# A change to a kernel

A Trainium2 kernel in raw Bass. Each change is traced through the code before it is run; then its result is given, and at the end why.

## The inputs

From the reference program:

~~~python
kernel_name = 'mk_seq_postln_d1_jaxref_r8_5db0ee'
~~~

The reference program's inputs, by name, type and shape:

~~~text
L0_attn_x: float32 [1, 2048, 128]
L0_attn_Wd_q_w: float32 [128, 64]
L0_attn_Wd_q_b: float32 [64]
L0_attn_Wu_q_w: float32 [64, 128]
L0_attn_Wu_q_b: float32 [128]
L0_attn_Wq_r_w: float32 [64, 128]
L0_attn_Wq_r_b: float32 [128]
L0_attn_Wk_r_w: float32 [128, 128]
L0_attn_Wk_r_b: float32 [128]
L0_attn_Wd_kv_w: float32 [128, 64]
L0_attn_Wd_kv_b: float32 [64]
L0_attn_Wu_k_w: float32 [64, 128]
L0_attn_Wu_k_b: float32 [128]
L0_attn_Wu_v_w: float32 [64, 128]
L0_attn_Wu_v_b: float32 [128]
L0_attn_Wo_w: float32 [128, 128]
L0_attn_Wo_b: float32 [128]
L0_ffn_weight: float32 [128, 128]
L0_ffn_bias: float32 [128]
~~~

## The kernel

This version passes the check below. Parts that the changes do not touch are left out, as marked.

~~~python
from contextlib import ExitStack
import numpy as np
import concourse.bass as bass
from concourse import mybir
ALU = mybir.AluOpType
ACT = mybir.ActivationFunctionType
AX = mybir.AxisListType
F32 = mybir.dt.float32
BF16 = mybir.dt.bfloat16
U32 = mybir.dt.uint32
I32 = mybir.dt.int32
P = 128
S = 2048
D = 128
H = 16
HD = D // H
DL = 64
QC = 512
NC = S // QC
QT = QC // P
KC = S // QC
HQ = 4
QROWS = HQ * HD
NQ = H // HQ
KB = S // P
NPART = 3
KROWS = NPART * NPART * HD
MROWS = NPART
VW = 32
STEPS = NQ * KB
LEAD = 4
FILLS = STEPS * HQ
PAIRS = FILLS // 2
BLK = 32
NB = D // BLK
FP6_MAX = 7.5
EPS_Q = 1e-30
EPS_LN = 1e-5
INV_TEMP = 1.0 / float(np.sqrt(H + DL + DL))
E0, R0, PVB, MISC = 0, 2, 6, 7
FIRST_PAIRS = 2 * (KB + LEAD)
ROUNDS = [("q", 0)] + [("k", n) for n in range(NC)] + [("q", n) for n in range(1, NC)]
DVE_ROUNDS = 1 + NC
ROPE_BANKS = ((E0, E0 + 1, PVB), (R0, R0 + 1, R0 + 2))
LAT_BANKS = (R0 + 3, MISC)
MISC_STEP = {"out0": 1, "oT": 4, "wo": 7, "max0": 12, "out1": 17, "max1": 28, "out2": 33, "xT": 39, "ffn": 42,
             "max2": 44, "out3": 49, "max3": 60}
MISC_USE = {name: n for n, name in enumerate(MISC_STEP)}
MISC_FIRST = 2
MISC_N = len(MISC_STEP)
FREE = FILLS - HQ * (KB + LEAD)
START = 2
QUANT_AT = (15, 16, 17, 19, 20, 22, 23, 25, 28, 29, 31, 32, 35)
QUANT_STEPS = len(QUANT_AT)
NEWTON = 12
RSQRT_MAGIC = float(0x5F3759DF)
NORM_GAP = 3
CHAIN_STEPS = NQ + 4 + 4 + 2 + (QUANT_STEPS - 1) + 4 + 4 + 2
TAIL_USE = {"out0": 0, "oT": 1, "wo": 2, "xT": 3, "ffn": 4}
def misc_before(c, name):
    if isinstance(c, int) and c == NC:
        return MISC_FIRST + MISC_N * NC - 1 + TAIL_USE[name]
    return MISC_FIRST + MISC_N * c + MISC_USE[name]
def tiles(ap):
    return ap.rearrange("p (t d) -> p t d", t=QT)
def spread(col, n):
    return col.unsqueeze(2).to_broadcast([P, n, BLK])
class Chain:
    def __init__(self, eng, semaphore, first=0):
        self.eng, self.sem, self.base, self.k = eng, semaphore, first, 0
    def did(self, ins):
        ins.then_inc(self.sem, 1)
        self.k += 1
    def need(self):
        self.eng.wait_ge(self.sem, self.base + self.k)
def build(nc, xT, x_rows, w_down, w_latent, w_kr, bias_cols, wv_bias, wo, wo_bias, w_ffn, ffn_bias,
          cosT, sinT, ones_rows, ident_in, out):
    nc.disable_value_cache = True
    q_parts = nc.dram_tensor("q_parts", (NC * NPART, P, QC), BF16, kind="Internal").ap()
    k_parts = nc.dram_tensor("k_parts", (NC * NPART, P, QC), BF16, kind="Internal").ap()
    with ExitStack() as ctx:
        def sb(name, shape, dt):
            return ctx.enter_context(nc.sbuf_tensor(name, shape, dt))
        def sem(name):
            return ctx.enter_context(nc.semaphore(name))
        KS = sb("KS", [P, NQ, NC, HQ, QC], BF16)
        QS = sb("QS", [P, NQ, HQ, QC], BF16)
        VS = sb("VS", [P, KB, H, VW], F32)
        probs = sb("probs", [P, 2, HQ, QC], F32)
        xT_sb = sb("xT_sb", [P, S], F32)
        lat = sb("lat", [P, S], F32)
        wd_sb = sb("wd_sb", [P, P], F32)
        wl_sb = sb("wl_sb", [P, 3, P], F32)
        wkr_sb = sb("wkr_sb", [P, 2, P], F32)
        bc_sb = sb("bc_sb", [P, 7], F32)
        bv_sb = sb("bv_sb", [1, P], F32)
        ones_row = sb("ones_row", [1, P], F32)
        wo_sb = sb("wo_sb", [P, P], F32)
        brow_sb = sb("brow_sb", [P, 2, P], F32)
        wf_sb = sb("wf_sb", [P, P], F32)
        wfT = sb("wfT", [P, P], F32)
        ident = sb("ident", [P, P], F32)
        identb = sb("identb", [P, P], BF16)
        work = sb("work", [P, 11, QC], F32)
        kq_bf = sb("kq_bf", [P, 2, NPART, QC], BF16)
# ... lines 106 to 122 left out
        blkinv = sb("blkinv", [P, QT * NB], F32)
        cos_sb = probs[:, 0, :, :].rearrange("p a b -> p (a b)")
        sin_sb = probs[:, 1, :, :].rearrange("p a b -> p (a b)")
        outT, o_rows, oT2, xres, r1, x1, qt_buf, qe_buf, qr_buf, xd, y = [work[:, i, :] for i in range(11)]
        xdT = oT2
        ps = ctx.enter_context(nc.psum_tensor("ps", [P, 8, QC], F32))
        down_loaded = sem("down_loaded")
        w_loaded = sem("w_loaded")
        x_loaded = [sem(f"x_loaded{i}") for i in range(NC)]
        table_loaded = [sem(f"table_loaded{i}") for i in range(NC)]
        wf_loaded = sem("wf_loaded")
        late_loaded = sem("late_loaded")
        consts_set = sem("consts_set")
        identb_set = sem("identb_set")
        lat_full = sem("lat_full")
        lat_ready = sem("lat_ready")
        proj_full = sem("proj_full")
        proj_used = sem("proj_used")
        rope_step = sem("rope_step")
        rope_in = sem("rope_in")
# ... lines 143 to 145 left out
        rest1 = sem("rest1")
        part2 = sem("part2")
        part3 = sem("part3")
        stored = sem("stored")
        v_full = sem("v_full")
        v_ready = sem("v_ready")
        wq_ready = sem("wq_ready")
        ones_loaded = sem("ones_loaded")
        k0_loaded = [sem(f"k0_loaded{i}") for i in range(NC)]
        k_loaded = [sem(f"k_loaded{i}") for i in range(NQ)]
        q_loaded = [sem(f"q_loaded{i}") for i in range(NQ)]
        max_loaded = [sem(f"max_loaded{i}") for i in range(NQ)]
        e_full = sem("e_full")
# ... lines 159 to 165 left out
        misc_full = sem("misc_full")
        misc_used = sem("misc_used")
# ... lines 168 to 175 left out
        y_stored = sem("y_stored")
        def bank(i):
            return ps[:, i, :]
        def exp_ring(c, n):
            free = n - FREE
            if isinstance(c, int) and free >= 2:
                return E0 + free % (PVB - E0), PVB - E0
            return E0 + n % 2, 2
        def first_pair(p):
            if p < 2 * KB:
                kc, a = divmod(p, KB // 2)
                return (2 * a, kc), (2 * a + 1, kc)
            mstep, half = divmod(p - 2 * KB, 2)
            return (mstep, 2 * half), (mstep, 2 * half + 1)
        misc_bf = ps[:, MISC, :].bitcast(BF16)[:, 0:P]
        sums = ps[:, MISC, :].rearrange("p (t i w) -> p t i w", t=QT, i=HQ)
        with nc.Block() as block:
            @block.sync
            def _(sp):
                def load_table(s):
                    cols = slice(s * QC, (s + 1) * QC)
                    for table, src in ((cos_sb, cosT), (sin_sb, sinT)):
                        sp.dma_start(table[:, cols], src[:, cols]).then_inc(table_loaded[s], 16)
                def load_x(s):
                    cols = slice(s * QC, (s + 1) * QC)
                    sp.dma_start(xT_sb[:, cols], xT[:, cols]).then_inc(x_loaded[s], 16)
                for dst, src in ((wd_sb[:], w_down), (bc_sb[:], bias_cols)):
                    sp.dma_start(dst, src).then_inc(down_loaded, 16)
                load_x(0)
                for dst, src in ((wl_sb[:], w_latent), (wkr_sb[:], w_kr)):
                    sp.dma_start(dst, src).then_inc(w_loaded, 16)
                load_table(0)
                sp.dma_start(wf_sb[:], w_ffn).then_inc(wf_loaded, 16)
                for s in range(1, NC):
                    load_x(s)
                    load_table(s)
                for dst, src in ((bv_sb[:], wv_bias), (ident[:], ident_in), (wo_sb[:], wo),
                                 (brow_sb[:, 0, :], wo_bias.partition_broadcast(P)),
                                 (brow_sb[:, 1, :], ffn_bias.partition_broadcast(P))):
                    sp.dma_start(dst, src).then_inc(late_loaded, 16)
                sp.dma_start(KS[KROWS:KROWS + MROWS].rearrange("p n c h s -> p (n c h) s"),
                             ones_rows.unsqueeze(1).to_broadcast([MROWS, H * NC, QC])).then_inc(ones_loaded, 16)
                def load_q(chunk, quad):
                    src = q_parts[bass.ds(chunk * NPART, NPART), quad * QROWS:(quad + 1) * QROWS, :]
                    for i in range(NPART):
                        rows = slice(i * NPART * HD, (i + 1) * NPART * HD)
                        sp.dma_start(QS[rows, quad, :, :].rearrange("p h s -> p (h s)"),
                                     src.rearrange("j (d h) s -> j d (h s)", h=HQ)).then_inc(q_loaded[quad], 16)
                def load_k(quad, s, signal):
                    for i in range(NPART):
                        rows = slice(i * NPART * HD, (i + 1) * NPART * HD)
                        src = k_parts[s * NPART + i, quad * QROWS:(quad + 1) * QROWS, :]
                        src = src.rearrange("(d h) s -> d (h s)", h=HQ).unsqueeze(0)
                        sp.dma_start(KS[rows, quad, s, :, :].rearrange("p h s -> p (h s)"),
                                     src.to_broadcast([NPART, HD, HQ * QC])).then_inc(signal, 16)
                for n, (which, s) in enumerate(ROUNDS):
                    dst = (k_parts if which == "k" else q_parts)[s * NPART:(s + 1) * NPART].rearrange("i p s -> p i s")
                    sp.wait_ge(part3, n + 1)
                    sp.dma_start(dst, kq_bf[:, n % 2, :, :]).then_inc(stored, 16)
                    sp.wait_ge(stored, 16 * (n + 1))
                    if n == 0:
# ... lines 237 to 245 left out
                def store_max(quad, misc_uses):
                    sp.wait_ge(misc_used, misc_uses)
                    rows = mT[0:NPART * HQ * QT, :]
                    dst = QS[KROWS:KROWS + NPART, quad, :, :].rearrange("i h (t q) -> i (h t) q", t=QT)
                    sp.dma_start(dst, rows).then_inc(max_loaded[quad], 16)
                store_max(0, MISC_FIRST)
                def store_y(c):
                    sp.wait_ge(y_ready, QT * (c + 1))
                    dst = out[bass.ds(c * QC, QC), :].rearrange("(t p) d -> p t d", p=P)
                    sp.dma_start(dst, tiles(y)).then_inc(y_stored, 16)
                def chunk_steps(c, last):
                    for quad in range(NQ):
                        if not (last and quad == NQ - 1):
                            store_max((quad + 1) % NQ, misc_before(c, f"max{quad}") + 1)
                        if quad == 0:
                            src = x_rows[bass.ds(c * QC, QC), :].rearrange("(t p) d -> p t d", p=P)
                            sp.dma_start(tiles(xres), src).then_inc(xres_loaded, 16)
                        if not last:
                            sp.wait_ge(e_full, FILLS * c + KB * HQ * (quad + 1))
                            load_q(c + 1, quad)
                        if quad == 2:
                            store_y(c)
# ... lines 268 to 273 left out
            def _(pe):
                def latents(s):
                    pe.wait_ge(x_loaded[s], 16)
                    if s >= 2:
                        pe.wait_ge(lat_ready, s - 1)
                    pe.matmul(bank(LAT_BANKS[s % 2]), wd_sb[:], xT_sb[:, s * QC:(s + 1) * QC],
                              start=True, stop=True).then_inc(lat_full, 1)
                def project(n):
                    which, s = ROUNDS[n]
                    cols = slice(s * QC, (s + 1) * QC)
                    if n > DVE_ROUNDS:
                        banks = ROPE_BANKS[0]
                        pe.wait_ge(rope_in, 3 * (n - DVE_ROUNDS))
                    elif n == DVE_ROUNDS:
                        banks = ROPE_BANKS[0]
                        pe.wait_ge(proj_used, n)
                    else:
                        banks = ROPE_BANKS[n % 2]
                        if n >= 2:
                            pe.wait_ge(proj_used, n - 1)
                    pe.wait_ge(lat_ready, s + 1)
                    if which == "k":
                        pe.matmul(bank(banks[0]), wkr_sb[:, 0, :], xT_sb[:, cols], start=True, stop=True)
                        pe.matmul(bank(banks[1]), wkr_sb[:, 1, :], xT_sb[:, cols], start=True, stop=True)
                        mm = pe.matmul(bank(banks[2]), wl_sb[DL:P, 0, :], lat[DL:P, cols], start=True, stop=True)
                    else:
                        pe.matmul(bank(banks[0]), wl_sb[0:DL, 1, :], lat[0:DL, cols], start=True, stop=True)
                        pe.matmul(bank(banks[1]), wl_sb[0:DL, 2, :], lat[0:DL, cols], start=True, stop=True)
                        mm = pe.matmul(bank(banks[2]), wl_sb[0:DL, 0, :], lat[0:DL, cols], start=True, stop=True)
                    mm.then_inc(proj_full, 1)
                def values(g):
                    if g == 0:
                        pe.wait_ge(lat_ready, NC)
                        pe.wait_ge(late_loaded, 16 * 5)
                    else:
                        pe.wait_ge(v_ready, g)
                    for t in range(QT):
                        kb = g * QT + t
                        pe.matmul(ps[:, MISC, t * P:(t + 1) * P], ones_row[:], bv_sb[:], start=True, stop=False)
                        mm = pe.matmul(ps[:, MISC, t * P:(t + 1) * P], lat[DL:P, kb * P:(kb + 1) * P],
                                       wl_sb[DL:P, 1, :], start=False, stop=True)
                    mm.then_inc(v_full, 1)
                pe.wait_ge(down_loaded, 16 * 2)
                latents(0)
                pe.wait_ge(w_loaded, 16 * 2)
                project(0)
                for s in range(NC):
                    if s:
                        latents(s)
                    project(1 + s)
                def max_fill(fill, quad, mstep, kc):
                    head, qt = divmod(mstep, QT)
                    mm = pe.matmul(bank(R0 + fill % 4), QS[0:KROWS, quad, head, qt * P:(qt + 1) * P],
                              KS[0:KROWS, quad, kc, head, :],
                              start=True, stop=True)
                    if fill % 2:
                        mm.then_inc(r_full, 1)
                def max_parts(splits):
                    pe.wait_ge(m_split, splits)
                    pe.transpose(misc_bf, mparts[:], identb[:]).then_inc(misc_full, 1)
                pe.wait_ge(proj_used, NC)
                pe.wait_ge(lat_ready, NC)
                pe.wait_ge(q_loaded[0], 16 * NPART)
                pe.wait_ge(consts_set, 7)
                for p in range(FIRST_PAIRS):
                    if p < 2 * KB and p % (KB // 2) == 0:
                        pe.wait_ge(k0_loaded[p // (KB // 2)], 16 * NPART)
                    if p == 2 * KB:
                        pe.wait_ge(k_loaded[1], 16 * NPART * NC)
                        pe.wait_ge(q_loaded[1], 16 * NPART)
                    if p >= 2:
                        pe.wait_ge(r_used, p - 1)
                    for i, (mstep, kc) in enumerate(first_pair(p)):
                        max_fill(2 * p + i, p // (2 * KB), mstep, kc)
                    if p in (0, 2, 4, 6):
                        values(p // 2)
                    if p in (3, 12, 20):
                        project(DVE_ROUNDS + (3, 12, 20).index(p))
                    if p == 8:
                        pe.wait_ge(v_ready, KB // QT)
                        pe.wait_ge(wq_ready, 1)
                        pe.transpose(ps[:, MISC, 0:P], wf_sb[:], ident[:]).then_inc(misc_full, 1)
                    if p == 2 * KB + 3:
                        pe.wait_ge(identb_set, 1)
                        pe.wait_ge(misc_used, 1)
                        max_parts(4)
                for quad in range(2, NQ):
                    pe.wait_ge(k_loaded[quad], 16 * NPART * NC)
                pe.wait_ge(ones_loaded, 16)
                pe.wait_ge(rope_in, 3 * (len(ROUNDS) - DVE_ROUNDS))
                def misc_job(c, name, splits=None):
                    pe.wait_ge(misc_used, misc_before(c, name))
                    if name.startswith("max"):
                        max_parts(splits)
                    elif name.startswith("out"):
                        pe.wait_ge(out_evac, START + NQ * c + int(name[3]))
                        for t in range(QT):
                            mm = pe.transpose(ps[:, MISC, t * P:(t + 1) * P], outT[:, t * P:(t + 1) * P], ident[:])
                        mm.then_inc(misc_full, 1)
                    elif name in ("oT", "xT"):
                        if name == "xT":
                            pe.wait_ge(xd_ready, c + 1)
                        rows = o_rows if name == "oT" else xd
                        for t in range(QT):
                            mm = pe.transpose(ps[:, MISC, t * P:(t + 1) * P], rows[:, t * P:(t + 1) * P], ident[:])
                        mm.then_inc(misc_full, 1)
                    else:
                        lhs, rhs = (oT2, wo_sb) if name == "wo" else (xdT, wfT)
                        for t in range(QT):
                            cols = slice(t * P, (t + 1) * P)
                            mm = pe.matmul(ps[:, MISC, cols], lhs[:, cols], rhs[:], start=True, stop=True)
                        mm.then_inc(misc_full, 1)
                def product_v(c, j, half):
                    quad, kb = divmod(j, KB)
                    cols = slice(half * QC // 2, (half + 1) * QC // 2) if kb else slice(0, QC)
                    if kb == 0 and half == 1:
                        return
                    if half == 0:
                        pe.wait_ge(e_used, START + FILLS * c + HQ * (j + 1))
                        if kb == 0:
                            pe.wait_ge(out_evac, START + NQ * c + quad)
                    for i in range(HQ):
                        mm = pe.matmul(ps[VW * i:VW * (i + 1), PVB, cols], VS[:, kb, quad * HQ + i, :],
                                       probs[:, j % 2, i, cols], start=(kb == 0), stop=(kb == KB - 1 and half == 1))
                    if kb == 0 or half == 1:
                        mm.then_inc(pv_done, 1)
                def exp_fill(c, j, i):
                    quad, kb = divmod(j, KB)
                    n, kc = HQ * j + i, kb // QT
                    pe.wait_ge(e_used, START + FILLS * c + n + 1 - exp_ring(c, n)[1])
                    pe.matmul(bank(exp_ring(c, n)[0]), KS[0:KROWS + MROWS, quad, kc, i, (kb % QT) * P:(kb % QT + 1) * P],
                              QS[0:KROWS + MROWS, quad, i, :], start=True, stop=True).then_inc(e_full, 1)
                def chunk_steps(c, last):
                    for j in range(STEPS):
                        quad, kb = divmod(j, KB)
                        ahead, mstep = divmod(j + KB + LEAD, KB)
                        with_max = not last or ahead < NQ
                        if last and HQ * j == FREE:
                            pe.wait_ge(r_used, FIRST_PAIRS + PAIRS * c + FREE // 2)
                        if kb == 0:
                            pe.wait_ge(max_loaded[quad], 16 * (c + 1))
                        if with_max and mstep == 0:
                            pe.wait_ge(q_loaded[ahead % NQ], 16 * NPART * (c + 1 + ahead // NQ))
                        for half in range(2):
                            exp_fill(c, j, 2 * half)
                            if with_max:
                                p = 2 * j + half
                                pe.wait_ge(r_used, FIRST_PAIRS + PAIRS * c + p - 1)
                                max_fill(2 * p, ahead % NQ, mstep, 2 * half)
                                max_fill(2 * p + 1, ahead % NQ, mstep, 2 * half + 1)
                            exp_fill(c, j, 2 * half + 1)
                            if j >= 1:
                                product_v(c, j - 1, half)
                        for name, step in MISC_STEP.items():
                            unit = int(name[3]) if name.startswith("max") else 0
                            if step == j and not (last and name.startswith("max") and unit == NQ - 1):
                                misc_job(c, name, 4 * (NQ * c + unit + 2))
                    for half in range(2):
                        product_v(c, STEPS - 1, half)
                pe.wait_ge(consts_set, 7)
                pe.wait_ge(v_ready, KB // QT)
                with pe.Fori(0, NC - 1) as c:
                    chunk_steps(c, False)
                chunk_steps(NC - 1, True)
                for name in TAIL_USE:
                    misc_job(NC, name)
            @block.scalar
            def _(act):
                def latents(s):
                    act.wait_ge(lat_full, s + 1)
                    act.activation(lat[:, s * QC:(s + 1) * QC], bank(LAT_BANKS[s % 2]), ACT.Identity,
                                   bias=bc_sb[:, 0:1]).then_inc(lat_ready, 1)
                def first_part(n):
                    act.wait_ge(qk_ready, n + 1)
                    if n >= 2:
                        act.wait_ge(stored, 16 * (n - 1))
                    act.copy(kq_bf[:, n % 2, 0, :], work[:, 4 + n % 2, :]).then_inc(part1, 1)
                def second_part(n):
                    act.wait_ge(rest1, n + 1)
                    act.copy(kq_bf[:, n % 2, 1, :], work[:, 6 + n % 2, :]).then_inc(part2, 1)
                def values(g):
                    act.wait_ge(v_full, g + 1)
                    act.wait_ge(consts_set, 7)
                    act.copy(VS[:, g * QT:(g + 1) * QT, :, 0:HD],
                             bank(MISC).rearrange("p (t h d) -> p t h d", t=QT, h=H)).then_inc(v_ready, 1)
                def rope_inputs(n):
                    act.wait_ge(proj_full, n + 1)
                    for i, (col, dst) in enumerate(((2, 2), (3, 8), (1, 4))):
                        act.activation(work[:, dst + n % 2, :], bank(ROPE_BANKS[0][i]), ACT.Identity,
                                       bias=bc_sb[:, col:col + 1]).then_inc(rope_in, 1)
                act.wait_ge(down_loaded, 16 * 2)
                latents(0)
                for n in range(DVE_ROUNDS):
                    if n + 1 < NC:
                        latents(n + 1)
                    if n:
                        second_part(n - 1)
                    first_part(n)
                second_part(DVE_ROUNDS - 1)
                values(0)
                values(1)
                rope_inputs(DVE_ROUNDS)
                values(2)
                values(3)
                act.wait_ge(misc_full, 1)
                act.copy(wfT[:], ps[:, MISC, 0:P]).then_inc(misc_used, 1)
                for n in range(DVE_ROUNDS, len(ROUNDS)):
                    if n > DVE_ROUNDS:
                        rope_inputs(n)
                    first_part(n)
                    second_part(n)
                act.wait_ge(misc_full, 2)
                act.copy(mT[:], misc_bf).then_inc(misc_used, 1)
                def evacuate(c, quad):
                    act.wait_ge(pv_done, START + STEPS * c + KB * (quad + 1))
                    act.wait_ge(misc_full, misc_before(c, f"out{quad}") + 1)
                    act.copy(outT, bank(PVB)).then_inc(out_evac, 1)
                def misc_out(c, name):
                    act.wait_ge(misc_full, misc_before(c, name) + 1)
                    if name.startswith("max"):
                        quad = int(name[3])
                        act.wait_ge(max_loaded[quad], 16 * (c + 1))
                        act.copy(mT[:], misc_bf).then_inc(misc_used, 1)
                    else:
                        act.copy(oT2 if name == "oT" else xdT, bank(MISC)).then_inc(misc_used, 1)
                def chunk_steps(c, last):
                    for j in range(STEPS):
                        quad, kb = divmod(j, KB)
                        act.wait_ge(pv_done, START + STEPS * c + j - 1)
                        for i in range(HQ):
                            n = HQ * j + i
                            act.wait_ge(e_full, FILLS * c + n + 1)
                            act.activation(probs[:, j % 2, i, :], bank(exp_ring(c, n)[0]), ACT.Exp,
                                           scale=INV_TEMP).then_inc(e_used, 1)
                        if kb == 0 and quad > 0:
                            evacuate(c, quad - 1)
                        for name, step in MISC_STEP.items():
                            if step + 1 == j and (name in ("oT", "xT") or name.startswith("max")):
                                if not (last and name == "max3"):
                                    misc_out(c, name)
                    evacuate(c, NQ - 1)
# ... lines 515 to 520 left out
            def _(dve):
# ... lines 522 to 524 left out
                    def blocks(ap):
                        return ap.rearrange("p (n b) -> p n b", b=BLK)
# ... lines 527 to 548 left out
                    elif k == 10:
                        chain.did(dve.tensor_tensor(d, d, e, ALU.mult))
                    elif k == 11:
                        chain.did(dve.scalar_tensor_tensor(r, d, -0.125, r, ALU.mult, ALU.add))
                    else:
                        dve.tensor_tensor(blocks(q), blocks(r), spread(sc, n), ALU.mult).then_inc(done, 1)
                dve.wait_ge(wf_loaded, 16)
                wchain = Chain(dve, dve_step)
                for k in range(QUANT_STEPS):
                    quantise_step(wchain, k, wf_sb[:], y[:, 0:P], y[:, P:2 * P], y[:, 2 * P:3 * P],
                                  y[:, 3 * P:4 * P], wf_sb[:], NB, wq_ready)
                chain = Chain(dve, rope_step)
                dve.wait_ge(down_loaded, 16 * 2)
                for n in range(DVE_ROUNDS):
# ... lines 563 to 567 left out
                    dve.wait_ge(table_loaded[s], 16 * 2)
                    dve.wait_ge(proj_full, n + 1)
                    if n >= 2:
                        dve.wait_ge(rest1, n - 1)
# ... lines 572 to 577 left out
                    dve.scalar_tensor_tensor(work[:, 2 + b, :], bank(banks[2]), bc_sb[:, plain:plain + 1],
                                             work[:, 2 + b, :], ALU.add, ALU.add).then_inc(proj_used, 1)
                    dve.wait_ge(proj_used, n + 1)
                    dve.tensor_tensor(work[:, 4 + b, :], work[:, 2 + b, :], work[:, 8 + b, :],
                                      ALU.add).then_inc(qk_ready, 1)
                def max_step(pair, before, parity, mstep):
                    half = pair % 2
                    dve.wait_ge(r_full, before + pair + 1)
                    dve.tensor_reduce(pmax[:, parity, mstep, 2 * half:2 * half + 2],
                                      ps[:, R0 + 2 * half:R0 + 2 * half + 2, :], AX.X, ALU.max).then_inc(r_used, 1)
                def unit_max(parity, used, splits):
                    dve.wait_ge(r_used, used)
                    if splits is not None:
                        dve.wait_ge(m_split, splits)
                    dve.tensor_reduce(negm[:], pmax[:, parity, :, :], AX.X, ALU.max, negate=True).then_inc(neg_ready, 1)
                for p in range(FIRST_PAIRS):
                    (m0, kc0), (m1, kc1) = first_pair(p)
# ... lines 595 to 602 left out
                def attn_rows(c, name):
                    quad = (int(name[3]) - 1) % NQ
                    dve.wait_ge(misc_full, misc_before(c, name) + 1)
                    chain.did(dve.reciprocal(rowsum_inv[:], sums[:, :, :, HD]))
                    chain.need()
                    dst = o_rows.rearrange("p (t n i d) -> p t n i d", t=QT, n=NQ, i=HQ)[:, :, quad, :, :]
                    dve.tensor_tensor(dst, sums[:, :, :, 0:HD],
                                      rowsum_inv[:].unsqueeze(3).to_broadcast([P, QT, HQ, HD]),
                                      ALU.mult).then_inc(misc_used, 1)
                def add_residual(c, name, src, dst):
                    dve.wait_ge(misc_full, misc_before(c, name) + 1)
                    dve.tensor_tensor(dst, bank(MISC), src, ALU.add).then_inc(misc_used, 1)
                def norm_step(c, k, name, src, dst, done=None):
# ... lines 616 to 624 left out
                    elif k == 2:
# ... lines 626 to 629 left out
                        dve.tensor_scalar(rstd[:].bitcast(I32), var_eps[:].bitcast(I32), -0.5, RSQRT_MAGIC,
                                          ALU.mult, ALU.add).then_inc(guess_ready, 1)
                    else:
                        dve.wait_ge(newton_step, NEWTON * (2 * c + (1 if name == "wo" else 2)))
                        for t in range(QT):
                            cols = slice(t * P, (t + 1) * P)
# ... lines 636 to 641 left out
                def after_attention(c, j):
                    for name, step in MISC_STEP.items():
                        if name.startswith("out") and j == step + 1 and not (c_is_tail(c) and name != "out0"):
                            attn_rows(c, name)
                    wo_at, ffn_at = MISC_STEP["wo"] + 1, MISC_STEP["ffn"] + 1
                    if j == wo_at:
                        dve.wait_ge(bias_added, 2 * c + 1)
                        add_residual(c, "wo", xres, r1)
                    if wo_at < j <= wo_at + 3:
                        norm_step(c, j - wo_at - 1, "wo", r1, x1)
                    if j == wo_at + 3 + NORM_GAP:
                        norm_step(c, 3, "wo", r1, x1, x1_ready)
                    if j in QUANT_AT:
                        k = QUANT_AT.index(j)
                        if k == 0:
                            dve.wait_ge(x1_ready, QT * (c + 1))
                        quantise_step(chain, k, x1, qt_buf, qe_buf, qr_buf, xd, xd, QT * NB, xd_ready)
                    if j == ffn_at:
                        dve.wait_ge(bias_added, 2 * c + 2)
                        add_residual(c, "ffn", r1, qt_buf)
                    if ffn_at < j <= ffn_at + 3:
                        norm_step(c, j - ffn_at - 1, "ffn", qt_buf, y)
                    if j == ffn_at + 3 + NORM_GAP:
                        dve.wait_ge(y_stored, START + 16 * c)
                        norm_step(c, 3, "ffn", qt_buf, y, y_ready)
                def c_is_tail(c):
                    return isinstance(c, int) and c == NC
                def chunk_steps(c, last):
                    for j in range(STEPS):
                        ahead, mstep = divmod(j + KB + LEAD, KB)
                        if j in (MISC_STEP["wo"] + 3, MISC_STEP["ffn"] + 3):
                            chain.need()
                        if not last or ahead < NQ:
                            for half in range(2):
                                max_step(2 * j + half, FIRST_PAIRS + PAIRS * c, ahead % 2, mstep)
                            if mstep == KB - 1:
                                unit_max(ahead % 2, FIRST_PAIRS + PAIRS * c + 2 * (j + 1), 4 * (NQ * c + ahead))
                        after_attention(c, j)
                dve.wait_ge(consts_set, 7)
                wsteps = wchain.k
                with dve.Fori(0, NC - 1) as c:
                    chain = Chain(dve, dve_step, wsteps + CHAIN_STEPS * c)
                    chunk_steps(c, False)
                    assert chain.k == CHAIN_STEPS, chain.k
                chain = Chain(dve, dve_step, wsteps + CHAIN_STEPS * (NC - 1))
                chunk_steps(NC - 1, True)
                chain = Chain(dve, dve_step, wsteps + CHAIN_STEPS * NC)
                for j in range(STEPS):
                    after_attention(NC, j)
            @block.gpsimd
            def _(pool):
                pool.memset(VS[:], 0.0).then_inc(consts_set, 1)
                pool.memset(ones_row[:], 1.0).then_inc(consts_set, 1)
                pool.wait_ge(consts_set, 1)
                pool.memset(VS[:, :, :, HD:HD + 1], 1.0).then_inc(consts_set, 1)
                pool.memset(work[:, 0:2, :], 1.0).then_inc(consts_set, 1)
                for i, first in enumerate((e_used, pv_done, out_evac, y_stored)):
                    pool.memset(start_sb[:, i:i + 1], 0.0).then_inc(first, START)
                pool.memset(zeros[:], 0.0).then_inc(consts_set, 1)
                pool.memset(three_halves[:], 1.5).then_inc(consts_set, 1)
                pool.memset(mparts[:], 0.0).then_inc(consts_set, 1)
                def split(n):
                    b = n % 2
                    pool.wait_ge(part1, n + 1)
                    if n >= 2:
                        pool.wait_ge(part2, n - 1)
                    pool.tensor_tensor(work[:, 6 + b, :], work[:, 4 + b, :], kq_bf[:, b, 0, :],
                                       ALU.subtract).then_inc(rest1, 1)
                    pool.wait_ge(part2, n + 1)
                    pool.wait_ge(rest1, n + 1)
                    pool.tensor_tensor(kq_bf[:, b, 2, :], work[:, 6 + b, :], kq_bf[:, b, 1, :],
                                       ALU.subtract).then_inc(part3, 1)
                for n in range(DVE_ROUNDS):
                    split(n)
                pool.wait_ge(late_loaded, 16 * 5)
                pool.tensor_copy(identb[:], ident[:]).then_inc(identb_set, 1)
                for n in range(DVE_ROUNDS, len(ROUNDS)):
                    s, b, done = ROUNDS[n][1], n % 2, n - DVE_ROUNDS
                    cols = slice(s * QC, (s + 1) * QC)
                    pool.wait_ge(table_loaded[s], 16 * 2)
                    pool.wait_ge(rope_in, 3 * (done + 1))
                    pool.tensor_tensor(work[:, 2 + b, :], work[:, 2 + b, :], cos_sb[:, cols],
                                       ALU.mult).then_inc(pool_rope, 1)
# ... lines 725 to 727 left out
                    pool.tensor_tensor(work[:, 4 + b, :], work[:, 4 + b, :], work[:, 2 + b, :],
                                       ALU.add).then_inc(pool_rope, 1)
                    pool.wait_ge(pool_rope, 3 * done + 3)
                    pool.tensor_tensor(work[:, 4 + b, :], work[:, 4 + b, :], work[:, 8 + b, :],
                                       ALU.add).then_inc(qk_ready, 1)
                    split(n)
                def mpart(i):
                    return mparts[:, i * HQ * QT:(i + 1) * HQ * QT]
                pool.wait_ge(consts_set, 7)
                def split_max(unit, misc_uses):
                    pool.wait_ge(neg_ready, unit + 1)
                    pool.wait_ge(misc_full, misc_uses)
                    pool.tensor_tensor(mpart(0), negm[:], zeros[:], ALU.add).then_inc(m_split, 1)
                    pool.wait_ge(m_split, 4 * unit + 1)
                    pool.tensor_tensor(negr[:], negm[:], mpart(0), ALU.subtract).then_inc(m_split, 1)
                    pool.wait_ge(m_split, 4 * unit + 2)
                    pool.tensor_tensor(mpart(1), negr[:], zeros[:], ALU.add).then_inc(m_split, 1)
                    pool.wait_ge(m_split, 4 * unit + 3)
                    pool.tensor_tensor(mpart(2), negr[:], mpart(1), ALU.subtract).then_inc(m_split, 1)
                split_max(0, 0)
                def newton(run):
                    pool.wait_ge(guess_ready, run + 1)
                    for k in range(0, NEWTON, 4):
                        if k:
                            pool.wait_ge(newton_step, NEWTON * run + k)
                        pool.tensor_tensor(nt[:], rstd[:], rstd[:], ALU.mult).then_inc(newton_step, 1)
                        pool.wait_ge(newton_step, NEWTON * run + k + 1)
                        pool.tensor_tensor(nt[:], nt[:], neg_half[:], ALU.mult).then_inc(newton_step, 1)
                        pool.wait_ge(newton_step, NEWTON * run + k + 2)
                        pool.tensor_tensor(nt[:], nt[:], three_halves[:], ALU.add).then_inc(newton_step, 1)
                        pool.wait_ge(newton_step, NEWTON * run + k + 3)
                        pool.tensor_tensor(rstd[:], rstd[:], nt[:], ALU.mult).then_inc(newton_step, 1)
                def add_bias(c, second):
                    if second:
                        pool.wait_ge(x1_ready, QT * (c + 1))
                    else:
                        pool.wait_ge(xres_loaded, 16 * (c + 1))
                    src, dst = (x1, r1) if second else (xres, xres)
                    pool.tensor_tensor(tiles(dst), tiles(src), brow_sb[:, int(second), :].unsqueeze(1).to_broadcast([P, QT, P]),
                                       ALU.add).then_inc(bias_added, 1)
                def chunk_steps(c, last):
                    add_bias(c, False)
                    split_max(NQ * c + 1, misc_before(c, "max0"))
                    newton(2 * c)
                    add_bias(c, True)
                    split_max(NQ * c + 2, misc_before(c, "max1"))
                    split_max(NQ * c + 3, misc_before(c, "max2"))
                    newton(2 * c + 1)
                    if not last:
                        split_max(NQ * c + 4, misc_before(c, "max3"))
# ... lines 778 to 784 left out
def kernel(**inputs):
# ... lines 786 to 794 left out
    bias_cols = np.stack([np.concatenate([a["Wd_q_b"], a["Wd_kv_b"]]), a["Wu_q_b"][order], a["Wq_r_b"][order],
                          a["Wq_r_b"][turned], a["Wu_k_b"][order], a["Wk_r_b"][order], a["Wk_r_b"][turned]], 1)
# ... lines 797 to 799 left out
    sign = np.where(order % 2 == 0, -1.0, 1.0).astype(np.float32)[:, None]
    arrays = {
        "xT": x.T, "x_rows": x,
        "w_down": np.concatenate([a["Wd_q_w"], a["Wd_kv_w"]], 1),
        "w_latent": w_latent,
        "w_kr": np.stack([a["Wk_r_w"][:, order], a["Wk_r_w"][:, turned]], 1),
        "bias_cols": bias_cols, "wv_bias": a["Wu_v_b"].reshape(1, D), "wo": a["Wo_w"], "wo_bias": a["Wo_b"],
        "w_ffn": a["L0_ffn_weight"], "ffn_bias": a["L0_ffn_bias"],
        "cosT": np.cos(angle), "sinT": np.sin(angle) * sign,
        "ones_rows": np.ones((MROWS, QC), mybir.dt.np(BF16)),
        "ident_in": np.eye(P, dtype=np.float32),
    }
    arrays = {k: np.ascontiguousarray(v) for k, v in arrays.items()}
    nc = bacc.Bacc("TRN2", target_bir_lowering=False, num_devices=1)
    args = [nc.dram_tensor(k, v.shape, mybir.dt.from_np(v.dtype), kind="ExternalInput").ap()
            for k, v in arrays.items()]
    out = nc.dram_tensor("out", (S + QC, D), F32, kind="ExternalOutput").ap()
# ... lines 817 to 820 left out
~~~

## The check

Each version is built for the chip and then run in the instruction-level simulator with its race detector on. The run must end, and the outputs must be finite and agree with the reference within bounds. A version can fail by a data race, a semaphore race, a deadlock, NaN or inf, wrong values, a read of memory that it has not written, or a refusal by the build. The simulator fills memory that was never written with NaN and refuses most reads of bytes that still belong to an earlier tile. The race detector takes semaphore waits and drains, with what follows from them, as order. Queue order serves between TensorE's matmuls and transposes, except in the row-tile case below; on another engine it does not order a compute instruction's write after an earlier compute instruction's read, whatever the distance. It also counts as data races, when nothing orders them, two engines on one PSUM bank and 32-partition quadrant, reads included; two matmuls from different row tiles of one tiling mode into one bank and quadrant; and two Pool instructions in which different Q7 cores both read or both write the same 16 partitions, the cores being counted from each operand's start partition. A wait on an engine's compute instruction covers its earlier compute instructions. Most reads of SBUF or PSUM bytes last written under another tensor's name are refused, padding included.

## Change 1, to the kernel above

~~~diff
--- before.py
+++ after.py
@@ -40,7 +40,8 @@
 E0, R0, PVB, MISC = 0, 2, 6, 7
 FIRST_PAIRS = 2 * (KB + LEAD)
 ROUNDS = [("q", 0)] + [("k", n) for n in range(NC)] + [("q", n) for n in range(1, NC)]
-DVE_ROUNDS = 1 + NC
+DVE_ROUNDS = 2 + NC
+WARM_UP = 16
 ROPE_BANKS = ((E0, E0 + 1, PVB), (R0, R0 + 1, R0 + 2))
 LAT_BANKS = (R0 + 3, MISC)
 MISC_STEP = {"out0": 1, "oT": 4, "wo": 7, "max0": 12, "out1": 17, "max1": 28, "out2": 33, "xT": 39, "ffn": 42,
@@ -93,8 +94,7 @@
         wl_sb = sb("wl_sb", [P, 3, P], F32)
         wkr_sb = sb("wkr_sb", [P, 2, P], F32)
         bc_sb = sb("bc_sb", [P, 7], F32)
-        bv_sb = sb("bv_sb", [1, P], F32)
-        ones_row = sb("ones_row", [1, P], F32)
+        bv_sb = sb("bv_sb", [P, P], F32)
         wo_sb = sb("wo_sb", [P, P], F32)
         brow_sb = sb("brow_sb", [P, 2, P], F32)
         wf_sb = sb("wf_sb", [P, P], F32)
@@ -126,6 +126,7 @@
         outT, o_rows, oT2, xres, r1, x1, qt_buf, qe_buf, qr_buf, xd, y = [work[:, i, :] for i in range(11)]
         xdT = oT2
         ps = ctx.enter_context(nc.psum_tensor("ps", [P, 8, QC], F32))
+        warm_set = sem("warm_set")
         down_loaded = sem("down_loaded")
         w_loaded = sem("w_loaded")
         x_loaded = [sem(f"x_loaded{i}") for i in range(NC)]
@@ -149,6 +150,7 @@
         stored = sem("stored")
         v_full = sem("v_full")
         v_ready = sem("v_ready")
+        v_biased = sem("v_biased")
         wq_ready = sem("wq_ready")
         ones_loaded = sem("ones_loaded")
         k0_loaded = [sem(f"k0_loaded{i}") for i in range(NC)]
@@ -209,7 +211,7 @@
                 for s in range(1, NC):
                     load_x(s)
                     load_table(s)
-                for dst, src in ((bv_sb[:], wv_bias), (ident[:], ident_in), (wo_sb[:], wo),
+                for dst, src in ((bv_sb[:], wv_bias.partition_broadcast(P)), (ident[:], ident_in), (wo_sb[:], wo),
                                  (brow_sb[:, 0, :], wo_bias.partition_broadcast(P)),
                                  (brow_sb[:, 1, :], ffn_bias.partition_broadcast(P))):
                     sp.dma_start(dst, src).then_inc(late_loaded, 16)
@@ -279,48 +281,56 @@
                     pe.matmul(bank(LAT_BANKS[s % 2]), wd_sb[:], xT_sb[:, s * QC:(s + 1) * QC],
                               start=True, stop=True).then_inc(lat_full, 1)
                 def project(n):
+                    for i in range(3):
+                        product(n, i)
+                def product(n, i):
                     which, s = ROUNDS[n]
                     cols = slice(s * QC, (s + 1) * QC)
-                    if n > DVE_ROUNDS:
-                        banks = ROPE_BANKS[0]
-                        pe.wait_ge(rope_in, 3 * (n - DVE_ROUNDS))
-                    elif n == DVE_ROUNDS:
-                        banks = ROPE_BANKS[0]
-                        pe.wait_ge(proj_used, n)
+                    banks = ROPE_BANKS[n % 2] if n < DVE_ROUNDS else ROPE_BANKS[0]
+                    if i == 0:
+                        pe.wait_ge(lat_ready, s + 1)
+                        if n > DVE_ROUNDS:
+                            pe.wait_ge(rope_in, 3 * (n - DVE_ROUNDS))
+                        elif n == DVE_ROUNDS:
+                            pe.wait_ge(proj_used, n)
+                        elif n >= 2:
+                            pe.wait_ge(proj_used, n - 1)
+                    if which == "q":
+                        mm = pe.matmul(bank(banks[i]), wl_sb[0:DL, (i + 1) % 3, :], lat[0:DL, cols], start=True, stop=True)
+                    elif i < 2:
+                        mm = pe.matmul(bank(banks[i]), wkr_sb[:, i, :], xT_sb[:, cols], start=True, stop=True)
                     else:
-                        banks = ROPE_BANKS[n % 2]
-                        if n >= 2:
-                            pe.wait_ge(proj_used, n - 1)
-                    pe.wait_ge(lat_ready, s + 1)
-                    if which == "k":
-                        pe.matmul(bank(banks[0]), wkr_sb[:, 0, :], xT_sb[:, cols], start=True, stop=True)
-                        pe.matmul(bank(banks[1]), wkr_sb[:, 1, :], xT_sb[:, cols], start=True, stop=True)
-                        mm = pe.matmul(bank(banks[2]), wl_sb[DL:P, 0, :], lat[DL:P, cols], start=True, stop=True)
-                    else:
-                        pe.matmul(bank(banks[0]), wl_sb[0:DL, 1, :], lat[0:DL, cols], start=True, stop=True)
-                        pe.matmul(bank(banks[1]), wl_sb[0:DL, 2, :], lat[0:DL, cols], start=True, stop=True)
-                        mm = pe.matmul(bank(banks[2]), wl_sb[0:DL, 0, :], lat[0:DL, cols], start=True, stop=True)
-                    mm.then_inc(proj_full, 1)
+                        mm = pe.matmul(bank(banks[i]), wl_sb[DL:P, 0, :], lat[DL:P, cols], start=True, stop=True)
+                    if i == 2:
+                        mm.then_inc(proj_full, 1)
                 def values(g):
-                    if g == 0:
-                        pe.wait_ge(lat_ready, NC)
-                        pe.wait_ge(late_loaded, 16 * 5)
-                    else:
+                    pe.wait_ge(lat_ready, NC)
+                    if g:
                         pe.wait_ge(v_ready, g)
                     for t in range(QT):
                         kb = g * QT + t
-                        pe.matmul(ps[:, MISC, t * P:(t + 1) * P], ones_row[:], bv_sb[:], start=True, stop=False)
                         mm = pe.matmul(ps[:, MISC, t * P:(t + 1) * P], lat[DL:P, kb * P:(kb + 1) * P],
-                                       wl_sb[DL:P, 1, :], start=False, stop=True)
+                                       wl_sb[DL:P, 1, :], start=True, stop=True)
                     mm.then_inc(v_full, 1)
+                pe.wait_ge(warm_set, 1)
+                for _ in range(WARM_UP):
+                    pe.matmul(bank(MISC), kq_bf[:, 0, 0, 0:P], kq_bf[:, 0, 0, :], start=True, stop=True)
                 pe.wait_ge(down_loaded, 16 * 2)
                 latents(0)
                 pe.wait_ge(w_loaded, 16 * 2)
                 project(0)
-                for s in range(NC):
-                    if s:
-                        latents(s)
-                    project(1 + s)
+                latents(1)
+                project(1)
+                latents(2)
+                latents(3)
+                project(2)
+                values(0)
+                project(3)
+                values(1)
+                project(4)
+                values(2)
+                project(5)
+                values(3)
                 def max_fill(fill, quad, mstep, kc):
                     head, qt = divmod(mstep, QT)
                     mm = pe.matmul(bank(R0 + fill % 4), QS[0:KROWS, quad, head, qt * P:(qt + 1) * P],
@@ -331,10 +341,10 @@
                 def max_parts(splits):
                     pe.wait_ge(m_split, splits)
                     pe.transpose(misc_bf, mparts[:], identb[:]).then_inc(misc_full, 1)
-                pe.wait_ge(proj_used, NC)
+                pe.wait_ge(proj_used, DVE_ROUNDS)
                 pe.wait_ge(lat_ready, NC)
                 pe.wait_ge(q_loaded[0], 16 * NPART)
-                pe.wait_ge(consts_set, 7)
+                pe.wait_ge(consts_set, 6)
                 for p in range(FIRST_PAIRS):
                     if p < 2 * KB and p % (KB // 2) == 0:
                         pe.wait_ge(k0_loaded[p // (KB // 2)], 16 * NPART)
@@ -345,13 +355,13 @@
                         pe.wait_ge(r_used, p - 1)
                     for i, (mstep, kc) in enumerate(first_pair(p)):
                         max_fill(2 * p + i, p // (2 * KB), mstep, kc)
-                    if p in (0, 2, 4, 6):
-                        values(p // 2)
-                    if p in (3, 12, 20):
-                        project(DVE_ROUNDS + (3, 12, 20).index(p))
+                    for n, first in ((DVE_ROUNDS, 1), (DVE_ROUNDS + 1, 13)):
+                        if p in (first, first + 2, first + 4):
+                            product(n, (p - first) // 2)
                     if p == 8:
                         pe.wait_ge(v_ready, KB // QT)
                         pe.wait_ge(wq_ready, 1)
+                        pe.wait_ge(late_loaded, 16 * 5)
                         pe.transpose(ps[:, MISC, 0:P], wf_sb[:], ident[:]).then_inc(misc_full, 1)
                     if p == 2 * KB + 3:
                         pe.wait_ge(identb_set, 1)
@@ -430,8 +440,8 @@
                                 misc_job(c, name, 4 * (NQ * c + unit + 2))
                     for half in range(2):
                         product_v(c, STEPS - 1, half)
-                pe.wait_ge(consts_set, 7)
-                pe.wait_ge(v_ready, KB // QT)
+                pe.wait_ge(consts_set, 6)
+                pe.wait_ge(v_biased, KB // QT)
                 with pe.Fori(0, NC - 1) as c:
                     chunk_steps(c, False)
                 chunk_steps(NC - 1, True)
@@ -453,7 +463,7 @@
                     act.copy(kq_bf[:, n % 2, 1, :], work[:, 6 + n % 2, :]).then_inc(part2, 1)
                 def values(g):
                     act.wait_ge(v_full, g + 1)
-                    act.wait_ge(consts_set, 7)
+                    act.wait_ge(consts_set, 6)
                     act.copy(VS[:, g * QT:(g + 1) * QT, :, 0:HD],
                              bank(MISC).rearrange("p (t h d) -> p t h d", t=QT, h=H)).then_inc(v_ready, 1)
                 def rope_inputs(n):
@@ -463,23 +473,21 @@
                                        bias=bc_sb[:, col:col + 1]).then_inc(rope_in, 1)
                 act.wait_ge(down_loaded, 16 * 2)
                 latents(0)
-                for n in range(DVE_ROUNDS):
-                    if n + 1 < NC:
-                        latents(n + 1)
-                    if n:
-                        second_part(n - 1)
+                latents(1)
+                latents(2)
+                first_part(0)
+                second_part(0)
+                latents(3)
+                for n in range(1, DVE_ROUNDS):
                     first_part(n)
-                second_part(DVE_ROUNDS - 1)
-                values(0)
-                values(1)
-                rope_inputs(DVE_ROUNDS)
-                values(2)
-                values(3)
-                act.wait_ge(misc_full, 1)
-                act.copy(wfT[:], ps[:, MISC, 0:P]).then_inc(misc_used, 1)
+                    second_part(n)
+                    if n >= 2:
+                        values(n - 2)
                 for n in range(DVE_ROUNDS, len(ROUNDS)):
-                    if n > DVE_ROUNDS:
-                        rope_inputs(n)
+                    rope_inputs(n)
+                    if n == DVE_ROUNDS:
+                        act.wait_ge(misc_full, 1)
+                        act.copy(wfT[:], ps[:, MISC, 0:P]).then_inc(misc_used, 1)
                     first_part(n)
                     second_part(n)
                 act.wait_ge(misc_full, 2)
@@ -552,6 +560,7 @@
                         chain.did(dve.scalar_tensor_tensor(r, d, -0.125, r, ALU.mult, ALU.add))
                     else:
                         dve.tensor_tensor(blocks(q), blocks(r), spread(sc, n), ALU.mult).then_inc(done, 1)
+                dve.memset(kq_bf[:, 0, 0, :], 0.0).then_inc(warm_set, 1)
                 dve.wait_ge(wf_loaded, 16)
                 wchain = Chain(dve, dve_step)
                 for k in range(QUANT_STEPS):
@@ -677,7 +686,7 @@
                             if mstep == KB - 1:
                                 unit_max(ahead % 2, FIRST_PAIRS + PAIRS * c + 2 * (j + 1), 4 * (NQ * c + ahead))
                         after_attention(c, j)
-                dve.wait_ge(consts_set, 7)
+                dve.wait_ge(consts_set, 6)
                 wsteps = wchain.k
                 with dve.Fori(0, NC - 1) as c:
                     chain = Chain(dve, dve_step, wsteps + CHAIN_STEPS * c)
@@ -691,7 +700,6 @@
             @block.gpsimd
             def _(pool):
                 pool.memset(VS[:], 0.0).then_inc(consts_set, 1)
-                pool.memset(ones_row[:], 1.0).then_inc(consts_set, 1)
                 pool.wait_ge(consts_set, 1)
                 pool.memset(VS[:, :, :, HD:HD + 1], 1.0).then_inc(consts_set, 1)
                 pool.memset(work[:, 0:2, :], 1.0).then_inc(consts_set, 1)
@@ -715,6 +723,11 @@
                     split(n)
                 pool.wait_ge(late_loaded, 16 * 5)
                 pool.tensor_copy(identb[:], ident[:]).then_inc(identb_set, 1)
+                def value_bias(g):
+                    pool.wait_ge(v_ready, g + 1)
+                    cols = VS[:, g * QT:(g + 1) * QT, :, 0:HD]
+                    bias = bv_sb[:].rearrange("p (h d) -> p h d", h=H).unsqueeze(1)
+                    pool.tensor_tensor(cols, cols, bias.to_broadcast([P, QT, H, HD]), ALU.add).then_inc(v_biased, 1)
                 for n in range(DVE_ROUNDS, len(ROUNDS)):
                     s, b, done = ROUNDS[n][1], n % 2, n - DVE_ROUNDS
                     cols = slice(s * QC, (s + 1) * QC)
@@ -731,9 +744,11 @@
                     pool.tensor_tensor(work[:, 4 + b, :], work[:, 4 + b, :], work[:, 8 + b, :],
                                        ALU.add).then_inc(qk_ready, 1)
                     split(n)
+                for g in range(KB // QT):
+                    value_bias(g)
                 def mpart(i):
                     return mparts[:, i * HQ * QT:(i + 1) * HQ * QT]
-                pool.wait_ge(consts_set, 7)
+                pool.wait_ge(consts_set, 6)
                 def split_max(unit, misc_uses):
                     pool.wait_ge(neg_ready, unit + 1)
                     pool.wait_ge(misc_full, misc_uses)
@@ -803,7 +818,7 @@
         "w_down": np.concatenate([a["Wd_q_w"], a["Wd_kv_w"]], 1),
         "w_latent": w_latent,
         "w_kr": np.stack([a["Wk_r_w"][:, order], a["Wk_r_w"][:, turned]], 1),
-        "bias_cols": bias_cols, "wv_bias": a["Wu_v_b"].reshape(1, D), "wo": a["Wo_w"], "wo_bias": a["Wo_b"],
+        "bias_cols": bias_cols, "wv_bias": a["Wu_v_b"], "wo": a["Wo_w"], "wo_bias": a["Wo_b"],
         "w_ffn": a["L0_ffn_weight"], "ffn_bias": a["L0_ffn_bias"],
         "cosT": np.cos(angle), "sinT": np.sin(angle) * sign,
         "ones_rows": np.ones((MROWS, QC), mybir.dt.np(BF16)),
~~~

### Trace

1. The hunks, in diff order.
- `DVE_ROUNDS = 2 + NC` is now 6 and `WARM_UP = 16` is new. With 8 entries in `ROUNDS`, rounds 0 to 5 go to VectorE and rounds 6 and 7 to ACT/Pool.
- `bv_sb` becomes `[P, P]` and `ones_row` goes.
- Semaphores `warm_set` and `v_biased` are new. The `bv_sb` load uses `partition_broadcast(P)`.
- PE: `project` splits into `product(n, i)`, `values` loses its bias matmul, warm-up matmuls go into bank 7, and the prologue order changes.
- PE: `proj_used` is awaited at 6, `consts_set` at 6, products are spread over p, and `v_biased` replaces `v_ready`.
- ACT: prologue reordered; `values(n - 2)` follows `second_part(n)`.
- DVE: a memset of `kq_bf[:, 0, 0, :]`.
- Pool: the ones memset goes, `value_bias` is added.
- Host: `wv_bias` is one-dimensional.

2. Constants. The remaining `consts_set` increments are VS zero, VS ones column, `work[:, 0:2]`, zeros, three_halves and mparts, six in all. Every printed wait for 7 becomes 6. The Pool's `wait_ge(consts_set, 1)` before the ones column now follows only the VS memset, so just that increment can meet it.

3. Warm-up. Who writes its operand? `dve.memset(kq_bf[:, 0, 0, :], 0.0).then_inc(warm_set, 1)` is placed before any VectorE wait, and PE waits `warm_set` 1. Stationary is [128,128] bf16, moving [128,512], and the output is one full fp32 bank: legal. `kq_bf` is next written by ACT `first_part(0)` after `qk_ready` 1. That follows VectorE's wait on `proj_full` 1, a PE instruction behind the warm-up, so both the read and the memset are ordered before it. Bank 7 is next written by `latents(1)`, also K=128 on PE, before any other engine reads it.

4. Latents and the first projections. PE issues latents 0, project 0, latents 1, project 1, latents 2 (`lat_ready` 1), latents 3 (`lat_ready` 2). ACT runs latents 0, 1, 2, then `first_part(0)`, `second_part(0)`, latents 3. Could ACT stall before latents 3? `qk_ready` 1 needs VectorE round 0, which needs `proj_full` 1 (already issued) and table 0. `rest1` 1 needs Pool `split(0)`, which needs `part1` 1. No cycle. Project 2 is ("k",1) and needs `lat_ready` 2 and `proj_used` 1. Bank 7 for latents 3 is free at `lat_ready` 2, and bank 5 for latents 2 at `lat_ready` 1.

5. Values. `values(0)` waits `lat_ready` 4, so ACT has read latents 3 out of bank 7. Then project 3 (`proj_used` 2), and `values(1)` on `v_ready` 1. ACT gives that after parts of round 2, whose product is already issued. Project 4 needs `proj_used` 3. `values(2)` needs `v_ready` 2, after ACT round 3. Project 5 needs `proj_used` 4, and `values(3)` needs `v_ready` 3, after ACT round 4. ACT's last trip n=5 does `values(3)`. Each wait points to work issued earlier. `first_part(2)` wants `stored` 16, from store 0, which needs only `part3` 1.

6. Row tiles in one bank. K=64 matmuls use rows 0-63 for q and 64-127 for the third k product and values. Bank 6 gets round 0 (rows 0-63), then round 2 (rows 64-127); between them is `proj_used` 1, from VectorE's read of round 0, itself behind `proj_full` 1. Bank 4 gets round 3 (k), then round 5 (q), with `proj_used` 4 between. Bank 6 gets round 4, then round 6, with `proj_used` 6 between. The values matmuls all use rows 64-127. The old two-row-tile accumulation in bank 7 is gone, and each output quarter now uses `start=True` with a single matmul, so no partial sum can be cleared.

7. Round 5 on VectorE: banks 2, 3, 4, work rows 3, 5, 9, table 1. The wait `rest1` 4 covers Pool's read of work[5] in round 3, and Pool waited for ACT's `part1` there. The lines choosing table columns and bias columns are left out in part; the verdict does not rest on them. The q matmul order `(i + 1) % 3` gives slices 1, 2, 0, the former order.

8. Fills and late products. `proj_used` 6 frees banks 2-4 and `lat_ready` 4 frees bank 5 before `max_fill`. `product(6, 0..2)` runs at p=1, 3, 5 after `proj_used` 6; `product(7, ...)` at 13, 15, 17 after `rope_in` 3. `proj_full` reaches 7 and 8 on i=2, so ACT reads only finished banks. Before exponentials PE waits `rope_in` 3*(8-6) = 6, all six reads.

9. Does ACT's write in `rope_inputs(6)` of work rows 2, 8, 4 race earlier reads? VectorE's reads of rows 2 and 8 in round 4 end by `qk_ready` 5, which ACT awaited. Row 4 was read by ACT's own copy and by Pool; `second_part(4)` waits `rest1` 5, raised by Pool after its wait on `part1` 5, so both reads are ordered. Round 7 with rows 3, 9, 5 follows likewise from `qk_ready` 6 and `rest1` 6. `qk_ready` has two producers, but Pool's seventh increment needs `rope_in` 3, issued after ACT saw six.

10. ACT's new place for `wfT`: after `rope_inputs(6)` (p=5) it waits `misc_full` 1 at p=8. PE there needs `k0_loaded[1]`, `v_ready` 4, `wq_ready` and `late_loaded` 80, none of which waits on ACT's round 6 in the printed lines. SP's load lines after each store are partly left out. `v_ready` 4 also closes bank 7 before the transpose, and `ident` is covered by the moved `late_loaded` wait.

11. `value_bias`. Operands are VS [P,4,16,8] fp32 and `bv_sb` broadcast to that shape, all in SBUF, three free dimensions, one partition start 0. The same rank is used in `attn_rows`. `bv_sb` is covered by Pool's earlier `late_loaded` 80, VS by `v_ready` g+1. Different g are disjoint and the ones column is untouched. Every Q7 core stays on its own partitions. The reader is `product_v`, behind `v_biased` 4. Does this stall `split_max(0)`, awaited at p=35? Pool needs `v_ready` 4 and round 7, whose product is at p=17; no cycle.

12. Tables alias `probs`. Pool reads table 3 in round 7; ACT's first exponential follows `first_part(7)` on `qk_ready` 8, so it is ordered. The bias values are unchanged: V plus a per-column bias in fp32 replaces the ones-row product.

13. No fault survives. The riskiest new access is Pool's in-place update of VS between ACT's copy and PE's read; `pool.wait_ge(v_ready, g + 1)` and `pe.wait_ge(v_biased, KB // QT)` close it. The residue is in the left-out VectorE and SP lines. The forecast is a pass.

Verdict before the run: it passes the check (chance of passing: 87 in 100).

### Result

The version passed the check.

## Why change 1 passed

A near version deadlocked:

~~~text
DeadlockException: Deadlock detected!
simulate(): machine quiescent with 37 timeline(s) still parked — deadlock:
  core 0 I-139: parked on SemWait { wait: SyncWait { sync_type: semaphore, id: 126, ant_name: Some("part3"), wait_mode: sem_ge_imm, wait_value: Some(7), wait_reg: None }, receive_overhead_ns: 0 }
  core 0 I-509: parked on SemWait { wait: SyncWait { sync_type: semaphore, id: 120, ant_name: Some("rope_in"), wait_mode: sem_ge_imm, wait_value: Some(3), wait_reg: None }, receive_overhead_ns: 29 }
[cut]
~~~

From that version to this one:

~~~diff
--- before.py
+++ after.py
@@ -484,9 +484,9 @@
                     if n >= 2:
                         values(n - 2)
-                act.wait_ge(misc_full, 1)
-                act.copy(wfT[:], ps[:, MISC, 0:P]).then_inc(misc_used, 1)
                 for n in range(DVE_ROUNDS, len(ROUNDS)):
-                    if n > DVE_ROUNDS:
-                        rope_inputs(n)
+                    rope_inputs(n)
+                    if n == DVE_ROUNDS:
+                        act.wait_ge(misc_full, 1)
+                        act.copy(wfT[:], ps[:, MISC, 0:P]).then_inc(misc_used, 1)
                     first_part(n)
                     second_part(n)
~~~

The place easiest to break is the call that starts the Pool rounds. With `DVE_ROUNDS = 2 + NC`, rounds 6 and 7 take their inputs from ACT. The base kernel called `rope_inputs(DVE_ROUNDS)` between its value copies, so the loop guard `if n > DVE_ROUNDS:` could skip it. This change removes that call, and the unconditional `rope_inputs(n)` replaces it.

The near version kept the guard without the call. At n=6 ACT went straight to `first_part(6)`, which waits for `qk_ready` 7. Pool's seventh `qk_ready` increment follows `pool.wait_ge(rope_in, 3 * (done + 1))`, which is 3, and nothing had raised `rope_in`. PE's `product(7, 0)` at p=13 waits for 3 as well.

The message shows this: I-509 is parked on `rope_in` 3, likely one of those two waits, and I-139 on `part3` 7, which is SP's wait to store round 6. The rule comes from the code: a wait needs an increment that is reached without it.

The moved `wfT` copy is not the cause, since `misc_full` 1 comes at p=8, before p=13. In the passing version three increments from round 6 and three from round 7 give the 6 that PE awaits before the exponentials.

On a chip. No chip run of this version is shown, and a pass in the simulator leaves that open.

The trace in hindsight. The forecast was right. 

Steps 8 to 10 decide: step 8 matches `rope_in` 3 and 6 to their readers, step 9 orders ACT's writes in `rope_inputs(6)`, and step 10 places the `wfT` wait after it and finds no cycle. They take the call for n=6 as given and do not quote the dropped guard on which it hangs; step 13 ranks the VS update as riskier.

Steps 7 and 10 lean partly on left-out VectorE and SP lines and say so; step 12 needs the Pool table read among the left-out lines. The pass settles those doubts for the simulator only.

To carry over. When a change moves the boundary between two producers of the same rounds and removes a special first call, check that the loop now makes that call in its first trip, by counting the increments against each wait on that semaphore.
